# A change to a kernel

A Trainium2 kernel in raw Bass. Each change is traced through the code before it is run; then its result is given, and at the end why.

## The inputs

From the reference program:

~~~python
kernel_name = 'mk_seq_postln_d1_jaxref_r8_12b81b'
~~~

The reference program's inputs, by name, type and shape:

~~~text
L0_attn_x: float32 [16, 512, 128]
L0_attn_W1_q: float32 [64, 256]
L0_attn_W2_q: float32 [64, 256]
L0_attn_W1_k: float32 [64, 128]
L0_attn_W2_k: float32 [64, 128]
L0_attn_Wv: float32 [128, 128]
L0_attn_bv: float32 [128]
L0_attn_Wo: float32 [128, 128]
L0_attn_bo: float32 [128]
L0_ffn_Wg_s: float32 [256, 128]
L0_ffn_Wu_s: float32 [256, 128]
L0_ffn_Wd_s: float32 [128, 256]
L0_ffn_Wg: float32 [8, 256, 128]
L0_ffn_Wu: float32 [8, 256, 128]
L0_ffn_Wd: float32 [8, 128, 256]
L0_ffn_Wr: float32 [8, 128]
L0_ffn_rb: float32 [8]
~~~

## The kernel

This version passes the check below. Parts that the changes do not touch are left out, as marked.

~~~python
import concourse.bass as bass
from concourse import mybir
# ... lines 3 to 8 stand in the diff
AX = mybir.AxisListType
P = 128
T = 512
NT = T // P
H = 16
DH = P // H
# ... lines 15 to 18 left out
SPLIT_UP = 1024.0
SCALE = 6.0 ** -0.5
NE = 8
FF = 256
EPS = 1e-5
UP = 64.0
# ... lines 25 to 29 left out
ROW = P + 2
UNIT = 2 * P
# ... lines 32 to 48 left out
def spread(ap, dim, n):
    shape = list(ap.shape)
    shape[dim] = n
    return ap.broadcast_to(shape)
def block_program(nc, x, x_cols, bo, rb, w_attention, w_experts, out):
    NB = x.shape[0]
    ctx = ExitStack()
    with ctx:
        def sb(name, shape, dt=FP32):
            return ctx.enter_context(nc.sbuf_tensor(name, shape, dt))
        def pb(name, shape, dt=FP32):
            return ctx.enter_context(nc.psum_tensor(name, shape, dt))
        def sem(name):
            return ctx.enter_context(nc.semaphore(name))
        attention = ExitStack()
        ident = sb("ident", [P, P])
        ident16 = sb("ident16", [P, P], FP16)
# ... lines 66 to 69 left out
        w_T = sb("w_T", [P, NX + 1, 2, 6, P], FP16)
        def w_raw(e):
            return w_T[:, e + 1].rearrange("p w k n -> p (w k n)").bitcast(FP32)
        xrow = sb("xrow", [P, 2, NT, 2, ROW])
        slot_i = sb("slot_i", [P, 2, 2, NT], I32)
        w_late = sb("w_late", [P, P + NE + 1])
        w_oT = w_late[:, 0:P]
# ... lines 77 to 83 stand in the diff
        oT = sb("oT", [P, T])
        ysum = sb("ysum", [P, NT, P])
        stats = sb("stats", [P, NT, 6])
        meanvar = sb("meanvar", [P, NT, 2])
        vareps = sb("vareps", [P, NT])
        rstd = sb("rstd", [P, NT])
        x1 = sb("x1", [P, 2, NT, P])
        x1T = sb("x1T", [P, 2, 2, T], FP16)
        wr_T = sb("wr_T", [P, 2, NE], FP16)
# ... lines 93 to 96 left out
        tri = sb("tri", [P, P], FP16)
        ones16 = sb("ones16", [P, P], FP16)
        picks = sb("picks", [P, NT, NE], FP16)
# ... lines 100 to 111 left out
        xT_sh = sb("xT_sh", [P, SLOTS // 2, 2, T], FP16)
        x1_in = sb("x1_in", [P, SLOTS // 2, NT, P])
        NRT = 2 * NB * T // UNIT + NE
        unit_f = sb("unit_f", [P, NRT])
        unit_first = sb("unit_first", [P, NRT])
        unit_i = sb("unit_i", [P, 2, NRT], I32)
        base8 = sb("base8", [P, NE])
        upto8 = sb("upto8", [P, NE, NE])
# ... lines 120 to 126 stand in the diff
        prodB = sb_a("prodB", [P, NT * HH, LINE])
        nrm = sb_a("nrm", [P, NT * HH])
        rs_c = sb_a("rs_c", [P, NT * HH])
        rs_a = sb_a("rs_a", [P, NT * HH])
        rs_b = sb_a("rs_b", [P, NT * HH])
        w_allT = sb_a("w_allT", [P, 4 * P])
        w_prevT = w_allT[:, 3 * P:4 * P]
        bv_cols = sb_a("bv_cols", [P, P])
        feat = sb_a("feat", [P, NT * HH, FEAT], FP16)
        qkT = sb_a("qkT", [P, 2, HP, 2, T], FP16)
        v_aug = sb_a("v_aug", [P, 2, NT, H, 32])
        probs = sb_a("probs", [P, 2, NCHUNK, CHUNK])
# ... lines 139 to 143 left out
        x1T_dram = nc.dram_tensor("x1T_scratch", (NB, P, 2, T), FP16).ap()
        rows_dram = nc.dram_tensor("rows_scratch", (TAIL + UNIT, ROW), FP32).ap()
        z_dram = nc.dram_tensor("z_scratch", (2 * NTOK, P), FP32).ap()
        S = [pb(f"S{i}", [P, CHUNK]) for i in range(2)]
        O = [pb(f"O{i}", [P, T]) for i in range(2)]
        W0 = pb("W0", [P, T])
        W1 = pb("W1", [P, T])
        W = [W0, W1]
        wts_in = sem("wts_in"); consts = sem("consts"); xin_in = [sem("xin_in0"), sem("xin_in1")]
        w_in = sem("w_in"); signs_done = sem("signs_done"); bo_full = sem("bo_full"); bo_read = sem("bo_read")
        xT_in = [sem("xT_in0"), sem("xT_in1")]
        pts_full = sem("pts_full"); pts_read = sem("pts_read"); val_full = sem("val_full"); val_read = sem("val_read")
        prodB_done = sem("prodB_done"); prodB_read = sem("prodB_read")
        feat_done = sem("feat_done"); featT_full = sem("featT_full"); featT_read = sem("featT_read")
        s_full = sem("s_full"); s_exp = sem("s_exp"); masked = sem("masked"); pv_done = sem("pv_done")
        o_read = sem("o_read")
        outT_full = sem("outT_full"); outT_read = sem("outT_read")
        oT_full = sem("oT_full"); oT_read = sem("oT_read")
        y_full = sem("y_full"); y_read = sem("y_read")
# ... lines 163 to 169 stand in the diff
        rows_ready = sem("rows_ready"); rows_out = [sem("rows_out0"), sem("rows_out1")]; mate_done = sem("mate_done"); bv_spread = sem("bv_spread")
        loads = [
            (w_late[:, :], w_attention[:, 4 * P:5 * P + NE + 1]),
            (bo_bc[:, :], bo.partition_broadcast(P)), (rb_bc[:, :], rb.partition_broadcast(P)),
        ]
# ... lines 175 to 181 stand in the diff
            body(0, 0, True, False)
            for b in range(1, PEEL):
                body(b, b % 2, False, False)
            with eng.Fori(PEEL // 2, NB // 2 - 1) as i:
                body(2 * i, 0, False, False)
                body(2 * i + 1, 1, False, False)
            body(NB - 2, 0, False, False)
            body(NB - 1, 1, False, True)
        def routes(b):
            return not (isinstance(b, int) and b < 2)
        def sends(b):
            return not (isinstance(b, int) and b < 3)
        def sent_before(b):
            return not (isinstance(b, int) and b < 4)
        def ahead(b):
            return not (isinstance(b, int) and b + 2 >= NB)
        def weights_at(b, k):
            places = ([(0, 3)] if NX % 2 else []) + [(c, g) for c in range(PEEL) for g in (1, 2)]
            return sorted(places).index((b, k)) if isinstance(b, int) and (b, k) in places else None
        assert NX == 2 * PEEL + 1
        def dispatch(pool, c, par, tiles, choices=(0, 1)):
            if tiles[0] == 0 and choices[0] == 0:
                pool.wait_ge(rows_ready, c + 1)
                pool.wait_ge(rows_copied, c + 1)
                pool.sem_inc(parted, 1)
            for t in tiles:
                for k in choices:
                    pool.indirect_dma_start(
                        out=rows_dram, in_=xrow[:, par, t, k, :], in_offset=None,
                        out_offset=bass.IndirectOffsetOnAxis(ap=slot_i[:, par, k, t:t + 1], axis=0),
                        bounds_check=TAIL - 1, oob_is_err=False).then_inc(rows_out[par], 16)
        def products(dst, many, one):
# ... lines 214 to 216 left out
            for i, l0, n in ((0, 0, 3), (1, 3, 2), (2, 5, 1)):
                yield d[:, 0, :, l0:l0 + n], q_many[:, :, i + 1:4], spread(q_one[:, :, i:i + 1], 2, n)
            for j, l0, n in ((1, 0, 1), (2, 1, 2), (3, 3, 3)):
                yield d[:, 1, :, l0:l0 + n], spread(k_many[:, :, j:j + 1], 2, n), k_one[:, :, 0:n]
        NSH = NTOK // UNIT
        ROUND = 14
        NRING = 12
# ... lines 224 to 230 left out
        silu = sb2("silu", [P, 2, 2 * UNIT])
# ... lines 232 to 235 left out
        rows = sb2("rows", [P, NRING, 2, ROW])
# ... lines 237 to 256 left out
        consts2 = sem("consts2"); w_hi = sem("w_hi"); w_lo = sem("w_lo")
        slot_end_done = sem("slot_end_done"); table_done = sem("table_done")
        pads_out = sem("pads_out")
        sh_in = [sem(f"sh_in{r}") for r in range(SLOTS // 2)]
        rt_in = [sem(f"rt_in{r}") for r in range(NRING)]
        xT2_full = sem("xT2_full"); xT2_read = sem("xT2_read")
        gu_full = sem("gu_full"); gate_silu = sem("gate_silu"); hid_done = sem("hid_done"); hi_done = sem("hi_done")
        lo_done = sem("lo_done"); down_full = sem("down_full"); acc_done = sem("acc_done")
        y_ready = sem("y_ready"); z_out = [sem(f"z_out{r}") for r in range(NRING)]
        z_in = [sem(f"z_in{r}") for r in range(ZRING)]; zsum_done = sem("zsum_done"); tot_done = sem("tot_done")
        eps_set = sem("eps_set"); stats2_done = sem("stats2_done"); aggr_done = sem("aggr_done")
        var2_done = sem("var2_done"); rstd2_done = sem("rstd2_done"); shift_done = sem("shift_done")
        res_done = sem("res_done"); res_out = [sem(f"res_out{k}") for k in range(4)]
        stats_step = sem("stats_step")
# ... lines 271 to 306 left out
        def _(sp):
# ... lines 308 to 310 left out
            for par in range(2):
                sp.sem_inc(x1_out[par], 16)
# ... lines 313 to 319 left out
            def store_x1(c, par):
                sp.wait_ge(x1_done, c + 1)
                sp.dma_start(x1_dram[bass.ds(c, 1)].rearrange("a (t p) d -> p (a t) d", p=P), x1[:, par])\
                    .then_inc(x1_out[par], 16)
# ... lines 324 to 333 left out
            def load_early(b):
                sp.wait_ge(x1_out[b % 2], 16 * (b // 2 + 1) + 16)
# ... lines 336 to 345 left out
            def shared(i, p):
                if slot_at(p) == 0:
                    first = isinstance(i, int) and i == 0
                    sp.wait_ge(acc_done, 2 * (EARLY // 2 - SLOTS // 2) + 2 if first else number_at(i, p))
# ... lines 350 to 368 left out
            for par in range(2):
                sp.wait_ge(x1T_out[par], 16 * NB // 2 + 16)
                sp.wait_ge(x1_out[par], 16 * NB // 2 + 16)
                sp.wait_ge(rows_out[par], 2 * NT * 16 * NB // 2 + 16)
# ... lines 373 to 403 left out
        def _(pool):
            steps = [0]
            def then_wait(ins):
                steps[0] += 1
                ins.then_inc(pool_step, 1)
# ... lines 409 to 412 left out
            for m in (ident, ident16):
                pool.affine_select(out=m[:, :], in_=m[:, :], compare_op=ALU.not_equal, fill=1.0, base=0,
                                   pattern=[[-1, P]], channel_multiplier=1).then_inc(consts, 1)
            pool.memset(minus_half[:, :], -0.5).then_inc(consts, 1)
            pool.memset(xT[:, :, 0:1], 0.0).then_inc(consts, 1)
            pool.memset(feat[:, :, :], 0.0).then_inc(consts, 1)
            pool.memset(v_aug[:, :, :, :, :], 0.0).then_inc(pool_step, 1)
            pool.wait_ge(pool_step, 3)
            for par in range(2):
                pool.memset(v_aug[:, par, :, :, DH:DH + 1].rearrange("p t h o -> p (t h) o"), 1.0)\
                    .then_inc(consts, 1)
            pool.iota(iota_i[:, :, :], pattern=[[0, NT], [1, NE]], base=-100, channel_multiplier=0)\
# ... lines 425 to 431 stand in the diff
                pool.memset(next_slot[:, e:e + 1], float(e * CAP)).then_inc(consts, 1)
            def line_products(c):
                pool.wait_ge(pts_read, 2 * (c + 1))
                pool.wait_ge(prodB_read, c)
                for dst, many, one in products(prodB, 0, 1):
                    pool.tensor_tensor(dst, many, one, ALU.mult).then_inc(prodB_done, 1)
            def inv_std(c):
                pool.wait_ge(var_done, c + 1)
                pool.tensor_tensor(rstd[:, :], vareps[:, :], minus_half[:, 0:NT], ALU.pow).then_inc(rstd_done, 1)
            def mask(b, g, chunks=range(NCHUNK)):
                for c in chunks:
                    pool.wait_ge(s_exp, NCHUNK * HP * b + NCHUNK * g + c + 1)
                    pool.sem_inc(parted, 1)
                    for first, step in SQUARES[c]:
                        v = probs[:, g % 2, c, :].rearrange("p (n k) -> p n k", k=P)[:, first::step, :]
# ... lines 447 to 449 left out
            pool.memset(pad_rows[:, :, 0:P + 1], 0.0).then_inc(pad_done, 1)
            pool.memset(pad_rows[:, :, P + 1:P + 2].bitcast(I32), 2 * NTOK).then_inc(pad_done, 1)
            pool.wait_ge(pad_done, 2)
            for par in range(2):
                pool.dma_start(rows_dram[TAIL + par * P:TAIL + (par + 1) * P], pad_rows[:, par, :])\
                    .then_inc(rows_out[par], 16)
# ... lines 456 to 509 left out
            def routed(i, p):
                q = slot_at(p)
                pool.wait_ge(y_ready, number_at(i, p) + 1)
                pool.sem_inc(parted, 1)
# ... lines 514 to 519 left out
            def sum_choices(b, slot, i):
                pool.wait_ge(z_in[slot], 32 * (i + 1))
                pool.tensor_tensor(z[:, slot, 0], z[:, slot, 0], z[:, slot, 1], ALU.add).then_inc(zsum_done, 1)
# ... lines 523 to 536 left out
        def _(pe):
            pe.wait_ge(consts, 4)
            def loads_of(c, par):
                return 16 * (c // 2 + 1) if isinstance(c, int) else 16 * ((c - par) // 2 + 1)
            def project_points(c, par, half):
# ... lines 542 to 546 left out
                for j in range(2):
# ... lines 548 to 550 left out
                    mm = pe.matmul(w[:, 2 * j * P:2 * (j + 1) * P].rearrange("p (a n) -> p a n", a=2)[:, :, 0:H * 4],
                                   xT[:, par, t * P:(t + 1) * P], w_prevT.rearrange("p (a n) -> p a n", a=2),
                                   start=False, stop=True, skip_group_check=True)
                mm.then_inc(pts_full, 1)
            def project_values(c, par):
                pe.wait_ge(pts_read, 2 * (c + 1))
                for t in range(NT):
                    mm = pe.matmul(W0[:, t * P:(t + 1) * P], xT[:, par, 1 + t * P:1 + (t + 1) * P], w_allT[:, 2 * P:3 * P],
                                   start=True, stop=True)
                mm.then_inc(val_full, 1)
            def transpose_feat(c, g):
# ... lines 562 to 566 left out
                for s in range(2):
                    for t in range(NT):
                        first = s * NT * H + t * H + 4 * g
                        mm = pe.transpose(w[:, s, t * P:(t + 1) * P],
                                          feat[:, first:first + 4, :].rearrange("p h f -> p (h f)"), ident16[:, :])
                mm.then_inc(featT_full, 1)
# ... lines 573 to 578 left out
            def scores(b, par, g, chunks):
                for c in chunks:
# ... lines 581 to 585 left out
                    for (j, kb), (cc, col) in PIECES.items():
                        if cc == c:
# ... lines 588 to 591 left out
                            mm = pe.matmul(S[(g + c) % 2][:, col:col + T - kb * P], k, q, start=True, stop=True)
                            if (j, kb) in BANK_MATE.values():
                                mm.then_inc(mate_done, 1)
                    mm.then_inc(s_full, 1)
            def weigh(b, par, g, blocks):
                n = HP * b + g
                if blocks[0] == 0:
                    pe.wait_ge(masked, NMASK * (n + 1))
                    if not (isinstance(n, int) and n < 2):
                        pe.wait_ge(o_read, n - 1)
                for kb in blocks:
                    for j in range(4):
                        c, col = PIECES[(j, kb)]
                        mm = pe.matmul(O[g % 2][32 * j:32 * j + 32, kb * P:T], v_aug[:, par, kb, 4 * g + j, :],
                                       probs[:, g % 2, c, col:col + T - kb * P], start=(kb == 0), stop=(kb == NT - 1),
                                       skip_group_check=True)
                if blocks[-1] == NT - 1:
                    mm.then_inc(pv_done, 1)
            def transpose_out(c, t, after):
                if t == 0:
                    pe.wait_ge(o_read, HP * (c + 1))
                    pe.wait_ge(pts_read, 2 * (c + 3) if after else 2 * NB)
                    if isinstance(c, int) and c == NB - 1:
                        pe.wait_ge(rank_read, NB - 1)
                    elif not (isinstance(c, int) and c < 2):
                        pe.wait_ge(rank_read, c)
                elif t == 1:
                    if after:
                        pe.wait_ge(val_read, c + 3)
                    else:
                        pe.wait_ge(featT_read, HP * NB)
                        pe.wait_ge(y_read, c)
                elif t > 1:
                    pe.wait_ge(outT_read, NT * c + t - 1)
                for g in range(HP):
                    mm = pe.transpose(W[(t + 1) % 2][:, g * P:(g + 1) * P], oT_raw[:, g, t * P:(t + 1) * P], ident[:, :])
                mm.then_inc(outT_full, 1)
            def transpose_o(c):
                pe.wait_ge(outT_read, NT * (c + 1))
                for t in range(NT):
# ... lines 632 to 640 stand in the diff
            project_points(0, 0, 1)
            project_values(0, 0)
            pe.wait_ge(bv_spread, 1)
            pe.matmul(W1[:, 0:P], bv_cols[:, :], w_oT, start=True, stop=True).then_inc(bo_full, 1)
            pe.wait_ge(consts, CONSTS)
            pe.wait_ge(bo_read, 1)
# ... lines 647 to 649 left out
            def transpose_x1(c, par, ranked, read, last=False):
                pe.wait_ge(split_done, c + 1)
# ... lines 652 to 655 left out
                halves = xrow[:, par, :, 0, 0:P].bitcast(FP16)
                w = W1[:, :].bitcast(FP16).rearrange("p (s n) -> p s n", s=2)
                for s in range(2):
                    for t in range(NT):
                        mm = pe.transpose(w[:, s, t * P:(t + 1) * P], halves[:, t, s * P:(s + 1) * P], ident16[:, :])
                mm.then_inc(x1T_full, 1)
            def router(c, par):
                pe.wait_ge(x1T_read, c + 1)
                for t in range(NT):
                    for n, (a, w) in enumerate(((0, 0), (0, 1), (1, 0))):
                        mm = pe.matmul(W1[:, t * NE:(t + 1) * NE], x1T[:, par, a, t * P:(t + 1) * P], wr_T[:, w, :],
                                       start=(n == 0), stop=(n == 2))
                mm.then_inc(logit_full, 1)
            def ranks(c, read=None):
                pe.wait_ge(picks_done, c + 1)
                if read is None and not (isinstance(c, int) and c > NB - 5):
# ... lines 672 to 675 left out
                pe.matmul(W1[:, 0:NT * NE], tri[:, :], picks[:, :, :].rearrange("p t e -> p (t e)"), start=True,
                          stop=False, skip_group_check=True)
                for t in range(NT):
                    n = NT - t
                    src = spread(picks[:, t:t + 1, :], 1, n)
                    mm = pe.matmul(W1[:, (t + 1) * NE:(NT + 1) * NE].rearrange("p (n e) -> p n e", n=n), ones16[:, :],
                                   src, start=False, stop=(t == NT - 1), skip_group_check=True)
                mm.then_inc(rank_full, 1)
            def body(b, par, first, last):
# ... lines 685 to 740 left out
                if not last:
                    if not first:
                        pe.wait_ge(y_read, b)
# ... lines 744 to 754 left out
            def gate_up(u, r, xT, e):
                if not (isinstance(u, int) and u < 2):
                    pe.wait_ge(hid_done, u - 1)
                for k in range(4):
                    for n, (a, w) in enumerate(((0, 0), (1, 0), (0, 1))):
                        mm = pe.matmul(S[r % 2][:, k * UNIT:(k + 1) * UNIT], weights(e, w, k), xT[:, a, :],
                                       start=(n == 0), stop=(n == 2))
                mm.then_inc(gu_full, 1)
# ... lines 763 to 766 left out
            def down(u, r, e):
                pe.wait_ge(lo_done, u + 1)
                par = r % 2
                for a in range(2):
                    n = 0
                    for k in range(2):
                        for h, w in ((0, 0), (0, 1), (1, 0)):
                            mm = pe.matmul(O[par][:, a * P:(a + 1) * P],
# ... lines 775 to 777 left out
                mm.then_inc(down_full, 1)
            def transposes(n, q, i):
# ... lines 780 to 783 left out
                for s in range(2):
                    for a in range(2):
                        src = rows[:, q, a, s * P // 2:(s + 1) * P // 2].bitcast(FP16)
                        mm = pe.transpose(w[:, s, a * P:(a + 1) * P], src, ident16[:, :])
                mm.then_inc(xT2_full, 1)
# ... lines 789 to 876 left out
        def _(act):
# ... lines 878 to 884 left out
            def copy_values(c, par):
                act.wait_ge(val_full, c + 1)
                act.copy(v_aug[:, par, :, :, 0:DH].rearrange("p t h d -> p (t h) d"),
                         W0[:, :].rearrange("p (n d) -> p n d", d=DH)).then_inc(val_read, 1)
            def exps(b, g, chunks):
                for c in chunks:
                    n = HP * b + g
                    act.wait_ge(s_full, NCHUNK * n + c + 1)
                    if c == 0 and not (isinstance(n, int) and n < 2):
                        act.wait_ge(pv_done, n - 1)
                    act.activation(probs[:, g % 2, c, :], S[(g + c) % 2][:, :], ACT.Exp,
                                   scale=-SCALE / SPLIT_UP ** 2).then_inc(s_exp, 1)
# ... lines 897 to 899 left out
                    act.wait_ge(outT_full, NT * b)
                act.copy(oT_raw[:, g, :], O[g % 2][:, :]).then_inc(o_read, 1)
            def copy_oT(c):
                act.wait_ge(oT_full, c + 1)
                act.copy(oT[:, :], W0[:, :]).then_inc(oT_read, 1)
            def copy_x1T(c, par):
# ... lines 906 to 911 stand in the diff
            def tanh_logits(c):
                act.wait_ge(logit_read, c + 1)
                act.activation(rt["prob"][:, :, :], rt["logit"][:, :, :], ACT.Tanh, scale=0.5).then_inc(tanh_done, 1)
            def load_columns(c, par):
                if not (isinstance(c, int) and c < 2):
                    act.wait_ge(val_full, c - 1)
                act.dma_start(xT[:, par, 1:T + 1], x_cols[bass.ds(c, 1)].rearrange("a p n -> p (a n)"))\
# ... lines 919 to 925 stand in the diff
            load_columns(1, 1)
            load_x(0, 0)
            load_x(1, 1)
            copy_points(0, 0)
            copy_points(0, 1)
            act.wait_ge(consts, CONSTS)
            copy_values(0, 0)
            def raise_weights(b, k):
                e = weights_at(b, k)
                if e is not None:
                    act.wait_ge(w2_in[e], 16)
                    act.wait_ge(w_lo, e)
                    act.activation(w_T[:, e, 0].rearrange("p k n -> p (k n)"), w_raw(e), ACT.Copy, scale=UP)\
                        .then_inc(w_hi, 1)
# ... lines 940 to 946 stand in the diff
                exps(b, 0, (1,))
                if not last:
                    copy_points(b + 1, 1)
                exps(b, 0, (2, 3))
                if not first:
                    copy_out(b - 1, 3)
# ... lines 953 to 959 stand in the diff
                    copy_oT(b - 1)
                exps(b, 2, (0,))
                if routes(b):
                    copy_x1T(b - 2, par)
                exps(b, 2, (1, 2, 3))
                if routes(b):
# ... lines 966 to 968 left out
                exps(b, 2, (4,))
                exps(b, 3, (0, 1))
                if routes(b):
                    tanh_logits(b - 2)
                exps(b, 3, (2, 3))
                raise_weights(b, 2)
                copy_out(b, 2)
                exps(b, 3, (4,))
# ... lines 977 to 980 left out
            def send(i, p):
# ... lines 982 to 984 left out
                for a in range(2):
                    ins = act.activation(y[:, q, a, :], O[p % 2][:, a * P:(a + 1) * P], ACT.Copy,
                                         scale=rows[:, q, a, P:P + 1])
                ins.then_inc(y_ready, 1)
            def gate(u, r):
                act.wait_ge(gu_full, u + 1)
                if not (isinstance(u, int) and u < 2):
                    act.wait_ge(hid_done, u - 1)
                act.activation(silu[:, r % 2, :], S[r % 2][:, 0:2 * UNIT], ACT.Silu, scale=1.0 / UP ** 2)\
# ... lines 994 to 1028 left out
            def pair(p, r, i):
                act.wait_ge(shift_done, p + 1)
                for h in range(2):
                    b = 2 * p + h
                    if not (isinstance(p, int) and p < 2):
                        act.wait_ge(res_out[2 * r + h], 16 * i)
                    for t in range(NT):
                        src = acc[:, bass.ds(NT * b + t, 1), :].rearrange("p o d -> p (o d)")
                        c = NT * h + t
                        ins = act.activation(res[:, r, c, :], src, ACT.Identity, scale=rstd2[:, r, c:c + 1],
                                             bias=shift2[:, r, c:c + 1])
                    ins.then_inc(res_done, 1)
            over_pairs(act, pair)
        @block.vector
        def _(dve):
            base, count = [0], [0]
            def chain(ins):
                ins.then_inc(dve_step, 1)
# ... lines 1047 to 1050 left out
            for cols in (both[:, :, 0, :, 1], both[:, :, 1, :, 0],
                         w_prevT.rearrange("p (s h c) -> p s h c", s=2, c=4)[:, :, :, 1]):
                dve.tensor_scalar(cols, cols, -1.0, None, ALU.mult).then_inc(signs_done, 1)
            def spread_bias():
                dve.wait_ge(wts_in, 16 * len(loads))
                dve.tensor_copy(bv_cols[:, :], spread(bv_col, 1, P)).then_inc(bv_spread, 1)
            def small_constants():
                dve.wait_ge(consts, CONSTS)
                dve.tensor_scalar(wr_T[:, 0, :], wr_cols, UP, None, ALU.mult).then_inc(rank_read, 1)
                dve.tensor_copy(iota_e[:, :, :], iota_i[:, :, :])
                dve.tensor_copy(rb4[:, :, :], spread(rb_bc[:, :].rearrange("p (o e) -> p o e", o=1), 1, NT))
                dve.wait_ge(rank_read, 1)
                dve.scalar_tensor_tensor(out=wr_T[:, 1, :], in0=wr_cols, scalar=UP, in1=wr_T[:, 0, :], op0=ALU.mult,
# ... lines 1064 to 1069 stand in the diff
                    ins = dve.tensor_tensor(dst, many, one, ALU.mult)
                chain(ins)
            def subtract_terms(c):
                dve.wait_ge(prodB_done, NPROD * (c + 1))
                chain(dve.tensor_tensor(prodA[:, :, :], prodA[:, :, :], prodB[:, :, :], ALU.subtract))
            def square_lines():
                chain(dve.tensor_tensor(prodB[:, :, :], prodA[:, :, :], prodA[:, :, :], ALU.mult))
            def sum_squares():
                chain(dve.tensor_reduce(nrm[:, :], prodB[:, :, :], AX.X, ALU.add))
            def inverse_norms():
                chain(dve.tensor_scalar(nrm[:, :], nrm[:, :], 1e-24, None, ALU.max))
                chain(dve.tensor_scalar(rs_a[:, :].bitcast(I32), nrm[:, :].bitcast(I32), -0.5, ROOT_SEED,
                                        ALU.mult, ALU.add))
                def error():
                    chain(dve.tensor_tensor(rs_b[:, :], rs_a[:, :], rs_a[:, :], ALU.mult))
                    chain(dve.tensor_tensor(rs_b[:, :], rs_b[:, :], nrm[:, :], ALU.mult))
                error()
                chain(dve.scalar_tensor_tensor(out=rs_a[:, :], in0=rs_b[:, :], scalar=-ROOT_FIRST, in1=rs_a[:, :],
                                               op0=ALU.add, op1=ALU.mult))
                error()
                chain(dve.scalar_tensor_tensor(out=rs_c[:, :], in0=rs_b[:, :], scalar=-10.0 / 3.0 * ROOT_GAIN ** 2,
                                               in1=rs_b[:, :], op0=ALU.add, op1=ALU.mult))
                chain(dve.scalar_tensor_tensor(out=rs_a[:, :], in0=rs_c[:, :], scalar=5.0 * ROOT_GAIN ** 4,
                                               in1=rs_a[:, :], op0=ALU.add, op1=ALU.mult))
            def write_features(c):
                rs = spread(rs_a[:, :].rearrange("p (h o) -> p h o", o=1), 2, LINE)
                chain(dve.scalar_tensor_tensor(out=prodB[:, :, :], in0=prodA[:, :, :], scalar=SPLIT_UP * ROOT_SCALE, in1=rs,
                                               op0=ALU.mult, op1=ALU.mult))
                dve.wait_ge(featT_full, HP * c)
                chain(dve.tensor_copy(feat[:, :, 0:LINE], prodB[:, :, :]))
                dve.tensor_tensor(feat[:, :, LINE:2 * LINE], prodB[:, :, :], feat[:, :, 0:LINE], ALU.subtract)\
# ... lines 1101 to 1106 left out
            def copy_feat(c, par, g):
                dve.wait_ge(featT_full, HP * c + g + 1)
                dve.tensor_copy(qkT[:, par, g, :, :].rearrange("p s n -> p (s n)"),
                                W[(g + 1) % 2][:, :].bitcast(FP16)).then_inc(featT_read, 1)
            def normalise(c, t):
                dve.wait_ge(outT_full, NT * c + t + 1)
                w = W[(t + 1) % 2][:, :].rearrange("p (h n) -> p h n", n=32)
                chain(dve.reciprocal(rden[:, t, :].rearrange("p (h o) -> p h o", o=1), w[:, :, DH:DH + 1]))
                dve.tensor_tensor(o_tok[:, t, :].rearrange("p (h d) -> p h d", d=DH), w[:, :, 0:DH],
                                  spread(rden[:, t, :].rearrange("p (h o) -> p h o", o=1), 2, DH), ALU.mult)\
# ... lines 1117 to 1124 stand in the diff
                for t in range(NT):
                    ins = dve.bn_stats(stats[:, t, :], ysum[:, t, :])
                chain(ins)
                dve.sem_inc(parted, 1)
                for t in range(NT):
# ... lines 1130 to 1135 stand in the diff
                for t in range(NT):
                    ins = dve.tensor_scalar(x1[:, par, t, :], ysum[:, t, :], meanvar[:, t, 0:1], rstd[:, t:t + 1],
                                            ALU.subtract, ALU.mult)
                ins.then_inc(x1_done, 1)
            def split(c, par):
                dve.wait_ge(x1_done, c + 1)
                dve.wait_ge(rows_out[par], 2 * NT * 16 * ((c - par) // 2) + 16)
                h = xrow[:, par, :, 0, 0:P].bitcast(FP16)
                chain(dve.tensor_scalar(h[:, :, 0:P], x1[:, par, :, :], UP, None, ALU.mult))
                dve.scalar_tensor_tensor(out=h[:, :, P:2 * P], in0=x1[:, par, :, :], scalar=UP,
                                         in1=h[:, :, 0:P], op0=ALU.mult, op1=ALU.subtract).then_inc(split_done, 1)
            def read_logits(c):
                dve.wait_ge(logit_full, c + 1)
                dve.scalar_tensor_tensor(out=rt["logit"][:, :, :], in0=W1[:, 0:NT * NE].rearrange("p (t e) -> p t e", t=NT),
                                         scalar=1.0 / UP ** 2, in1=rb4[:, :, :], op0=ALU.mult, op1=ALU.add)\
# ... lines 1151 to 1155 left out
            def pick(c, k):
                prob, eq, cand, rest = (rt[n][:, :, :] for n in ("prob", "eq", "cand", "rest"))
                if k == 0:
                    dve.wait_ge(tanh_done, c + 1)
                    chain(dve.tensor_scalar(prob, prob, 0.5, 0.5, ALU.mult, ALU.add))
                for src in ((prob, rest)[k],):
                    if k:
                        chain(dve.scalar_tensor_tensor(out=rest, in0=one[:, 0], scalar=-4.0, in1=prob, op0=ALU.mult,
                                                       op1=ALU.add))
                    chain(dve.tensor_reduce(rmax[:, k, :], src, AX.X, ALU.max))
                    chain(dve.tensor_tensor(eq, src, per_expert(rmax[:, k, :]), ALU.is_equal))
                    chain(dve.tensor_tensor(cand, eq, iota_e[:, :, :], ALU.mult))
                    chain(dve.tensor_reduce(rmin[:, :], cand, AX.X, ALU.min))
                    chain(dve.tensor_tensor(one[:, k], cand, per_expert(rmin[:, :]), ALU.is_equal))
                if k:
                    dve.tensor_tensor(picks[:, :, :], one[:, 0], one[:, 1], ALU.add).then_inc(picks_done, 1)
            def note_picks(c, par):
                tail = xrow[:, par].rearrange("p t k w -> p k t w")
                dve.tensor_scalar(tail[:, :, :, P], rmax[:, :, :], 1.0 / (UP * H_UP), None, ALU.mult)
                chain(dve.tensor_copy(tail[:, :, :, P + 1].bitcast(I32), place_i[:, :, :]))
                dve.tensor_scalar(place_i[:, :, :], place_i[:, :, :], T, None, ALU.add)
            def per_expert(v):
                return spread(v.rearrange("p (t o) -> p t o", o=1), 2, NE)
            def slots(c, par):
                dve.wait_ge(rank_full, c + 1)
                slot = rt["slot"][:, :, :]
                chain(dve.tensor_tensor(slot, W1[:, 0:NT * NE].rearrange("p (t e) -> p t e", t=NT),
                                        spread(next_slot[:, :].rearrange("p (o e) -> p o e", o=1), 1, NT), ALU.add))
                dve.tensor_tensor(next_slot[:, :], next_slot[:, :], W1[:, NT * NE:(NT + 1) * NE], ALU.add)\
                    .then_inc(rank_read, 1)
                for k in range(2):
                    ins = dve.tensor_tensor(oneslot[:, k], one[:, k], slot, ALU.mult)
# ... lines 1188 to 1198 stand in the diff
            subtract_terms(0)
            square_lines()
            sum_squares()
            inverse_norms()
# ... lines 1203 to 1215 stand in the diff
                    slots(b - 3, 1 - par)
                if not first:
                    normalise(b - 1, 0)
                    normalise(b - 1, 1)
                if not last:
                    subtract_terms(b + 1)
                if not last:
                    square_lines()
                if not first:
                    normalise(b - 1, 2)
                    normalise(b - 1, 3)
# ... lines 1227 to 1233 stand in the diff
                if routes(b) and not last:
                    read_logits(b - 2)
                if not first:
                    residual(b - 1, 1 - par)
                if last:
                    variance(NB - 2)
                    read_logits(NB - 3)
                    norm_out(NB - 2, 0)
                    split(NB - 2, 0)
                    choose(NB - 3, 1)
                    read_logits(NB - 2)
                    slots(NB - 3, 1)
                    choose(NB - 2, 0)
                if not last:
                    for g in range(HP):
                        copy_feat(b + 1, 1 - par, g)
# ... lines 1250 to 1257 stand in the diff
                if e is not None:
                    dve.wait_ge(w_hi, e + 1)
# ... lines 1260 to 1266 stand in the diff
                body(b, b % 2, False, False)
            start = base[0]
            with dve.Fori(PEEL // 2, NB // 2 - 1) as i:
                base[0] = start + (i - PEEL // 2) * (2 * per)
                body(2 * i, 0, False, False)
                assert count[0] == per, count[0]
                body(2 * i + 1, 1, False, False)
                assert count[0] == per
            base[0] = start + (NB // 2 - 1 - PEEL // 2) * 2 * per
# ... lines 1276 to 1278 left out
            def number_units():
# ... lines 1280 to 1282 left out
                chain(dve.tensor_tensor(sch["count"][:, :], next_slot[:, :], base8[:, :], ALU.subtract))
# ... lines 1284 to 1286 left out
                dve.tensor_scalar(sch["gap"][:, :], sch["units"][:, :], -float(UNIT), float(CAP), ALU.mult, ALU.add)
                chain(dve.tensor_tensor(sch_sum[:, :, :], upto8[:, :, :],
                                        spread(sch["units"][:, :].rearrange("p (o e) -> p o e", o=1), 1, NE), ALU.mult))
                chain(dve.tensor_reduce(sch["end"][:, :], sch_sum[:, :, :], AX.X, ALU.add))
            def compare_units():
                end, gap = (spread(sch[n][:, :].rearrange("p (o e) -> p o e", o=1), 1, NRT) for n in ("end", "gap"))
                u = spread(unit_f[:, :].rearrange("p (u o) -> p u o", o=1), 2, NE)
                chain(dve.tensor_tensor(past[:, 0], u, end, ALU.is_ge))
                chain(dve.tensor_tensor(past[:, 1], past[:, 0], gap, ALU.mult))
            def place_units():
                dve.tensor_reduce(unit_expert[:, :], past[:, 0], AX.X, ALU.add)
                chain(dve.tensor_reduce(unit_gap[:, :], past[:, 1], AX.X, ALU.add))
                chain(dve.tensor_tensor(unit_gap[:, :], unit_gap[:, :], unit_first[:, :], ALU.add))
                dve.tensor_scalar(unit_row[:, :], unit_gap[:, :], float(TAIL), None, ALU.min)
                chain(dve.scalar_tensor_tensor(out=turn_parts[:, :, :],
                                               in0=unit_expert[:, :].rearrange("p (i r) -> p i r", r=TURN),
                                               scalar=float(NE - 1),
                                               in1=spread(powers[:, :].rearrange("p (o r) -> p o r", o=1), 1, NRT // TURN),
                                               op0=ALU.min, op1=ALU.mult))
                chain(dve.tensor_reduce(turn_f[:, :], turn_parts[:, :, :], AX.X, ALU.add))
                dve.tensor_copy(turn_experts[:, :], turn_f[:, :]).then_inc(table_done, 1)
            def copy_xT(n, q, i):
                dve.wait_ge(xT2_full, n + 1)
                if not (isinstance(n, int) and n < 2):
# ... lines 1311 to 1314 left out
            def add_shared(u, m, r, slot, half):
                dve.wait_ge(down_full, u + 1)
                dst = acc[:, bass.ds(2 * m, 2), :] if not isinstance(m, int) else acc[:, 2 * m:2 * m + 2, :]
                dve.scalar_tensor_tensor(out=dst.rearrange("p a d -> p (a d)"), in0=O[r % 2][:, 0:UNIT],
                                         scalar=1.0 / (UP * H_UP), in1=x1_in[:, slot, 2 * half:2 * half + 2].rearrange("p a d -> p (a d)"),
                                         op0=ALU.mult, op1=ALU.add).then_inc(acc_done, 1)
# ... lines 1321 to 1388 left out
            def add_routed(b, slot):
                dve.wait_ge(zsum_done, b + 1)
                batch = acc[:, bass.ds(NT * b, NT), :]
                dve.tensor_tensor(batch, batch, z[:, slot, 0], ALU.add).then_inc(tot_done, 1)
            def statistics(b, h):
                dve.wait_ge(tot_done, b + 1)
                dve.sem_inc(parted, 1)
                for t in range(NT):
                    src = acc[:, bass.ds(NT * b + t, 1), :].rearrange("p o d -> p (o d)")
                    ins = dve.bn_stats(stats2[:, NT * h + t, :], src)
                ins.then_inc(stats2_done, 1)
            def aggregate(b, r, h):
                dve.wait_ge(stats2_done, b + 1)
                dve.sem_inc(parted, 1)
                for t in range(NT * h, NT * (h + 1)):
                    ins = dve.bn_aggr(meanvar2[:, r, t, :], stats2[:, t, :])
                ins.then_inc(aggr_done, 1)
            def shift_pair(p, r):
                dve.wait_ge(rstd2_done, p + 1)
                dve.scalar_tensor_tensor(out=shift2[:, r, :], in0=meanvar2[:, r, :, 0], scalar=-1.0, in1=rstd2[:, r, :],
                                         op0=ALU.mult, op1=ALU.mult).then_inc(shift_done, 1)
            def pair(p, r, i):
# ... lines 1411 to 1419 left out
                dve.tensor_tensor(vareps2[:, r, :], meanvar2[:, r, :, 1], eps8[:, :], ALU.add).then_inc(var2_done, 1)
# ... lines 1421 to 1458 left out
~~~

## The check

Each version is built for the chip and then run in the instruction-level simulator with its race detector on. The run must end, and the outputs must be finite and agree with the reference within bounds. A version can fail by a data race, a semaphore race, a deadlock, NaN or inf, wrong values, a read of memory that it has not written, or a refusal by the build. The simulator fills memory that was never written with NaN and refuses most reads of bytes that still belong to an earlier tile.

## Change 1, to the kernel above

~~~diff
--- before.py
+++ after.py
@@ -3,6 +3,7 @@
 from contextlib import ExitStack
 FP32 = mybir.dt.float32
 FP16 = mybir.dt.float16
+BF16 = mybir.dt.bfloat16
 I32 = mybir.dt.int32
 ALU = mybir.AluOpType
 ACT = mybir.ActivationFunctionType
@@ -77,7 +78,11 @@
         wr_cols = w_late[:, P:P + NE]
         bv_col = w_late[:, P + NE:P + NE + 1]
         bo_bc = sb("bo_bc", [P, P])
-        xres = sb("xres", [P, 2, NT, P])
+        x_in = sb("x_in", [P, 2, NT, P])
+        bo_rest = sb("bo_rest", [P, P])
+        bo_parts = sb("bo_parts", [P, P], BF16)
+        shares = sb("shares", [P, P], BF16)
+        nmr = sb("nmr", [P, NT])
         oT_raw = sb("oT_raw", [P, HP, T])
         rden = sb("rden", [P, NT, H])
         o_tok = sb("o_tok", [P, NT, P])
@@ -120,7 +125,6 @@
         powers = sb("powers", [P, 6])
         def sb_a(name, shape, dt=FP32):
             return attention.enter_context(nc.sbuf_tensor(name, shape, dt))
-        x_in = sb_a("x_in", [P, 2, NT, P])
         xT = sb_a("xT", [P, 2, T + 1])
         p12 = sb_a("p12", [P, 2, 2, NT, H, 4])
         prodA = sb_a("prodA", [P, NT * HH, LINE])
@@ -163,7 +167,7 @@
         var_done = sem("var_done"); rstd_done = sem("rstd_done")
         x1_done = sem("x1_done"); x1_out = [sem("x1_out0"), sem("x1_out1")]
         dve_step = sem("dve_step"); pool_step = sem("pool_step")
-        xres_done = sem("xres_done"); parted = sem("parted"); pad_done = sem("pad_done"); split_done = sem("split_done"); rows_copied = sem("rows_copied")
+        bo_split = sem("bo_split"); nmr_done = sem("nmr_done"); rows_hi = sem("rows_hi"); parted = sem("parted"); pad_done = sem("pad_done"); split_done = sem("split_done"); rows_copied = sem("rows_copied")
         x1T_full = sem("x1T_full"); x1T_read = sem("x1T_read"); x1T_out = [sem("x1T_out0"), sem("x1T_out1")]
         logit_full = sem("logit_full"); logit_read = sem("logit_read"); tanh_done = sem("tanh_done")
         picks_done = sem("picks_done"); rank_full = sem("rank_full"); rank_read = sem("rank_read")
@@ -175,7 +179,7 @@
         w2_in = [sem(f"w2_in{e}") for e in range(NX)]
         NMASK = sum(len(v) for v in SQUARES.values())
         NPROD = 6
-        CONSTS = 11 + NE
+        CONSTS = 12 + NE
         CONSTS2 = 9 + NE
         PEEL = 4
         def over_batches(eng, body):
@@ -425,7 +429,8 @@
                 .then_inc(consts, 1)
             pool.iota(place_i[:, :, :], pattern=[[NTOK, 2], [P, NT]], base=0, channel_multiplier=1).then_inc(consts, 1)
             pool.memset(ones16[:, :], 1.0).then_inc(consts, 1)
-            pool.wait_ge(consts, 10)
+            pool.memset(shares[:, :], 1.0 / 32).then_inc(consts, 1)
+            pool.wait_ge(consts, 11)
             pool.affine_select(out=tri[:, :], in_=ones16[:, :], compare_op=ALU.is_gt, fill=0.0, base=0,
                                pattern=[[1, P]], channel_multiplier=-1).then_inc(consts, 1)
             for e in range(NE):
@@ -632,9 +637,15 @@
                     mm = pe.transpose(W0[:, t * P:(t + 1) * P], o_tok[:, t, :], ident[:, :])
                 mm.then_inc(oT_full, 1)
             def project_out(c):
+                if isinstance(c, int) and c == 0:
+                    pe.wait_ge(bo_split, 6)
                 pe.wait_ge(oT_read, c + 1)
+                pe.matmul(W0[:, :].rearrange("p (t n) -> p t n", t=NT), shares[0:96, :],
+                          spread(bo_parts[0:96, :].rearrange("p (o n) -> p o n", o=1), 1, NT), start=True, stop=False,
+                          skip_group_check=True)
                 for t in range(NT):
-                    mm = pe.matmul(W0[:, t * P:(t + 1) * P], oT[:, t * P:(t + 1) * P], w_oT, start=True, stop=True)
+                    mm = pe.matmul(W0[:, t * P:(t + 1) * P], oT[:, t * P:(t + 1) * P], w_oT, start=False, stop=True,
+                                   skip_group_check=True)
                 mm.then_inc(y_full, 1)
             pe.wait_ge(signs_done, 3)
             project_points(0, 0, 0)
@@ -906,6 +917,18 @@
                 act.wait_ge(x1T_full, c + 1)
                 act.wait_ge(x1T_out[par], 16 * ((c - par) // 2) + 16)
                 act.copy(x1T[:, par].rearrange("p s n -> p (s n)"), W1[:, :].bitcast(FP16)).then_inc(x1T_read, 1)
+            def norm_rows(c, par):
+                act.wait_ge(nmr_done, c + 1)
+                act.wait_ge(x1_out[par], 16 * ((c - par) // 2) + 16)
+                for t in range(NT):
+                    ins = act.activation(x1[:, par, t, :], ysum[:, t, :], ACT.Identity, scale=rstd[:, t:t + 1],
+                                         bias=nmr[:, t:t + 1])
+                ins.then_inc(x1_done, 1)
+            def high_rows(c, par):
+                act.wait_ge(x1_done, c + 1)
+                act.wait_ge(rows_out[par], 2 * NT * 16 * ((c - par) // 2) + 16)
+                act.activation(xrow[:, par, :, 0, 0:P].bitcast(FP16)[:, :, 0:P], x1[:, par, :, :], ACT.Copy, scale=UP)\
+                    .then_inc(rows_hi, 1)
             def copy_rows(c, par):
                 act.wait_ge(split_done, c + 1)
                 act.copy(xrow[:, par, :, 1, 0:P], xrow[:, par, :, 0, 0:P]).then_inc(rows_copied, 1)
@@ -919,7 +942,7 @@
                     .then_inc(xT_in[par], 16)
             def load_x(c, par):
                 if not (isinstance(c, int) and c < 2):
-                    act.wait_ge(xres_done, c - 1)
+                    act.wait_ge(y_read, c - 1)
                 act.dma_start(x_in[:, par], x[bass.ds(c, 1)].rearrange("a (t p) d -> p (a t) d", p=P))\
                     .then_inc(xin_in[par], 16)
             load_columns(0, 0)
@@ -940,7 +963,8 @@
             def body(b, par, first, last):
                 if ahead(b):
                     load_columns(b + 2, par)
-                    load_x(b + 2, par)
+                if not first and not isinstance(b, int) or isinstance(b, int) and b >= 2:
+                    load_x(b, par)
                 exps(b, 0, (0,))
                 if not last:
                     copy_points(b + 1, 0)
@@ -953,7 +977,13 @@
                 exps(b, 0, (4,))
                 if not last:
                     copy_values(b + 1, 1 - par)
-                exps(b, 1, (0, 1, 2, 3))
+                exps(b, 1, (0, 1))
+                if routes(b):
+                    norm_rows(b - 2, par)
+                exps(b, 1, (2,))
+                if routes(b):
+                    high_rows(b - 2, par)
+                exps(b, 1, (3,))
                 copy_out(b, 0)
                 exps(b, 1, (4,))
                 if not first:
@@ -1064,6 +1094,17 @@
                                          op1=ALU.subtract)
                 dve.wait_ge(bo_full, 1)
                 dve.tensor_tensor(bo_bc[:, :], W1[:, 0:P], bo_bc[:, :], ALU.add).then_inc(bo_read, 1)
+                dve.wait_ge(bo_read, 1)
+                dve.tensor_copy(bo_parts[:, :], bo_bc[:, :]).then_inc(bo_split, 1)
+                dve.wait_ge(bo_split, 1)
+                dve.tensor_tensor(bo_rest[:, :], bo_bc[:, :], bo_parts[:, :], ALU.subtract).then_inc(bo_split, 1)
+                dve.wait_ge(bo_split, 2)
+                for rows in (slice(32, 64), slice(64, 96)):
+                    dve.tensor_copy(bo_parts[rows, :], bo_rest[rows, :]).then_inc(bo_split, 1)
+                dve.wait_ge(bo_split, 4)
+                dve.tensor_tensor(bo_rest[64:96, :], bo_rest[64:96, :], bo_parts[64:96, :], ALU.subtract).then_inc(bo_split, 1)
+                dve.wait_ge(bo_split, 5)
+                dve.tensor_copy(bo_parts[64:96, :], bo_rest[64:96, :]).then_inc(bo_split, 1)
             def line_terms(c):
                 dve.wait_ge(pts_read, 2 * (c + 1))
                 for dst, many, one in products(prodA, 1, 0):
@@ -1117,8 +1158,9 @@
                     .then_inc(outT_read, 1)
             def residual(c, par):
                 dve.wait_ge(y_full, c + 1)
-                dve.wait_ge(xres_done, c + 1)
-                dve.tensor_tensor(ysum[:, :, :], W0[:, :].rearrange("p (t n) -> p t n", t=NT), xres[:, par, :, :],
+                dve.wait_ge(x1_done, c)
+                dve.wait_ge(xin_in[par], 16 * (c // 2 + 1) if isinstance(c, int) else 16 * ((c - par) // 2 + 1))
+                dve.tensor_tensor(ysum[:, :, :], W0[:, :].rearrange("p (t n) -> p t n", t=NT), x_in[:, par, :, :],
                                   ALU.add).then_inc(y_read, 1)
             def variance(c):
                 dve.wait_ge(y_read, c + 1)
@@ -1130,6 +1172,15 @@
                     ins = dve.bn_aggr(meanvar[:, t, :], stats[:, t, :])
                 chain(ins)
                 dve.tensor_scalar(vareps[:, :], meanvar[:, :, 1], EPS, None, ALU.add).then_inc(var_done, 1)
+            def shift_mean(c):
+                dve.wait_ge(rstd_done, c + 1)
+                dve.scalar_tensor_tensor(out=nmr[:, :], in0=meanvar[:, :, 0], scalar=-1.0, in1=rstd[:, :],
+                                         op0=ALU.mult, op1=ALU.mult).then_inc(nmr_done, 1)
+            def split_low(c, par):
+                dve.wait_ge(rows_hi, c + 1)
+                h = xrow[:, par, :, 0, 0:P].bitcast(FP16)
+                dve.scalar_tensor_tensor(out=h[:, :, P:2 * P], in0=x1[:, par, :, :], scalar=UP,
+                                         in1=h[:, :, 0:P], op0=ALU.mult, op1=ALU.subtract).then_inc(split_done, 1)
             def norm_out(c, par):
                 dve.wait_ge(rstd_done, c + 1)
                 dve.wait_ge(x1_out[par], 16 * ((c - par) // 2) + 16)
@@ -1188,11 +1239,6 @@
                 chain(ins)
                 chain(dve.tensor_reduce(slot_f[:, :, :], oneslot[:, :, :, :], AX.X, ALU.add))
                 dve.tensor_copy(slot_i[:, par], slot_f[:, :, :]).then_inc(rows_ready, 1)
-            def add_bias(c, par):
-                dve.wait_ge(xin_in[par], 16 * (c // 2 + 1) if isinstance(c, int) else 16 * ((c - par) // 2 + 1))
-                dve.tensor_tensor(xres[:, par, :, :], x_in[:, par, :, :],
-                                  spread(bo_bc[:, :].rearrange("p (o n) -> p o n", o=1), 1, NT), ALU.add)\
-                    .then_inc(xres_done, 1)
             spread_bias()
             line_terms(0)
             small_constants()
@@ -1203,13 +1249,12 @@
             write_features(0)
             for g in range(HP):
                 copy_feat(0, 0, g)
-            add_bias(0, 0)
             def body(b, par, first, last):
                 count[0] = 0
                 if sends(b):
                     choose(b - 3, 1 - par)
                 if routes(b):
-                    norm_out(b - 2, par)
+                    shift_mean(b - 2)
                 if not last:
                     line_terms(b + 1)
                 if sends(b):
@@ -1227,7 +1272,7 @@
                 if not last:
                     sum_squares()
                 if routes(b):
-                    split(b - 2, par)
+                    split_low(b - 2, par)
                 if not last:
                     inverse_norms()
                     write_features(b + 1)
@@ -1250,8 +1295,6 @@
                         lower_weights(b, g)
                         if g == 1 and not first:
                             variance(b - 1)
-                        if g == 2:
-                            add_bias(b + 1, 1 - par)
                 base[0] = base[0] + count[0]
             def lower_weights(b, k):
                 e = weights_at(b, k)
@@ -1260,7 +1303,7 @@
                     dve.scalar_tensor_tensor(out=w_T[:, e, 1].rearrange("p k n -> p (k n)"), in0=w_raw(e), scalar=UP,
                                              in1=w_T[:, e, 0].rearrange("p k n -> p (k n)"), op0=ALU.mult,
                                              op1=ALU.subtract).then_inc(w_lo, 1)
-            per = 4 + (4 + 9 + 2) + 2 + 1 + 13 + 3
+            per = 4 + (4 + 9 + 2) + 2 + 13 + 3
             base[0] = count[0]
             body(0, 0, True, False)
             for b in range(1, PEEL):
~~~

### Trace

1. Hunks in order.
- BF16 alias.
- `xres` goes. `x_in` moves to the lasting allocations, with new `bo_rest`, `bo_parts`, `shares`, `nmr`. The `sb_a` copy of `x_in` goes.
- Semaphore `xres_done` goes; `bo_split`, `nmr_done`, `rows_hi` come.
- `CONSTS` becomes 12+NE. Pool memsets `shares` and waits for 11.
- PE `project_out`: a bias matmul into W0, then four accumulating ones.
- ACT: `norm_rows`, `high_rows`, a later `load_x`, a split exps(b,1).
- DVE: bias splitting, `residual` from `x_in`, `shift_mean`, `split_low`; `add_bias` goes; `per` drops by 1.

2. Constants. Is 11 right? The increments before tri are 2 selects, minus_half, xT, feat, 2 v_aug, iota_i, place_i, ones16, shares: 11. Tri makes 12, and NE slots follow. PE passes `pe.wait_ge(consts, CONSTS)` before the batches, so `shares` is written before its first read.

3. Bias values. `bo_bc` after `bo_read` holds the same row on every partition, because `bv_cols` is spread and `bo` is partition-broadcast. `bo_parts` rows 0:32 hold the high bf16 part. `bo_rest` is the remainder after wait 1. Rows 32:64 and 64:96 take bf16 of it (counts 3, 4). After wait 4 rows 64:96 of the rest lose that middle part (5), and after wait 5 they are rounded into `bo_parts` (6). Each RAW has a semaphore wait between its instructions. With weight 1/32 over 32 identical rows per part, K=96 sums high+middle+low, close to fp32. Input pairs start in one quadrant (0/0 or 64/64), so nothing there is illegal for DVE.

4. Bias matmul. Stationary is [96,128] bf16, moving is [96,4,128] with a zero step, and the output is [128,4,128] fp32: 512 columns, one bank. The start flag clears the bank's bits, and this matmul then sets them on all 512 columns. The four fp32 matmuls with `start=False` each add on their own 128 columns. Is W0 free? It follows `pe.wait_ge(oT_read, c + 1)`, as before. For c=0 `pe.wait_ge(bo_split, 6)` covers `bo_parts`. Can that wait hang? DVE's part needs `bo_full`, which PE issues before the batches. It does not.

5. `x_in` reuse. Load 2 in body 2 waits y_read>=1, so residual(0) has read slot 0. In a middle body b, `load_x(b, par)` waits b-1, which residual(b-2) supplies in DVE body b-1. The last, NB-1, is an int >=2 and loads too. The condition skips 0 and 1, which were loaded before. residual(c) waits xin_in 16, 16, 32, 32, ..., and the next increment on that semaphore follows its own y_read, so no different increment can meet the wait. Circular wait? residual(b-2) needs ACT's copy_oT(b-2) and norm_rows(b-3), both in ACT body b-1, before the load in body b.

6. `ysum`. Now ACT reads it, so can residual overwrite too early? residual(b-1) waits x1_done>=b-1, which needs norm_rows(b-2) complete. For c=0 the wait is 0; for c=1, in body 2, norm_rows(0) supplies 1. At the end ACT supplies NB-2 counts (c=0..NB-3); residual(NB-2) waits NB-2, then norm_out(NB-2) on DVE makes NB-1. The two incrementing engines are therefore ordered.

7. `nmr`, `rstd`, `meanvar`, `vareps`. shift_mean(b-2) waits `rstd_done`, and ACT waits `nmr_done`. Next rstd write: Pool's inv_std(b-1) waits for variance(b-1), which is after residual(b-1), hence after norm_rows(b-2). The next nmr write is in body b+1, also later. `vareps` is rewritten after DVE passed rstd_done, so Pool's read is over. `meanvar` is read by shift_mean and rewritten later on DVE, whose queue is strict FIFO, with `chain` waits between. The value is x*rstd - mean*rstd, the same normalisation.

8. `x1`. norm_rows(c) overwrites c-2's rows. Readers are SP's store (waited through `x1_out`), high_rows on ACT (`rows_hi` reached DVE, whose `split_done` ACT then waited in copy_rows), and split_low(c-2), covered by that same `split_done` wait. high_rows waits x1_done c+1 for its own engine's write, which is the needed semaphore.

9. `xrow` and removed waits. DVE's `split` waited `rows_out`; that now sits in high_rows. Do note_picks(c) (tail columns) and slots(c) (`slot_i`) stay behind dispatch(c-2)? split_low(c) waits rows_hi c+1, and both come later on DVE, so the order carries over. PE's reading of the old halves ended before copy_x1T(c-2) passed `x1T_full` on ACT. split_low takes ACT's rounded half after `rows_hi`. Values are unchanged.

10. Step count. The only chain removed from the steady body is the one in `split`; `norm_out`, `shift_mean`, `split_low` and `add_bias` have none. So `per` falls by 1, and the assert holds. The last body uses `split` with its chain, and its count is not asserted.

11. Deadlock on ACT. norm_rows(b-2) in exps(b,1) needs variance(b-2) (body b-1), Pool's inv_std, and shift_mean after choose(b-3), whose tanh is in ACT body b-1. DVE needs no later ACT work for it. high_rows needs dispatch(b-4), made ready by slots in body b-1. Pool's body order is left out: were inv_std or that dispatch behind mask(b,1), ACT would hang, but no printed line shows it.

12. Space. Lasting bytes change by -4096 (xres) +4096 (x_in) +512+256+256+16 = +1040 per partition. The attention overlay shrinks by 4096. The total cannot be formed. Later-phase buffers now overlay other attention tensors, and their handoff is left out.

13. Weighing. The riskiest new access is ACT's read of `ysum`, closed by `dve.wait_ge(x1_done, c)`. The `rows_out` order is carried by `dve.wait_ge(rows_hi, c + 1)`. No printed line gives a fault. What remains is a hang through Pool's unseen order, then overlay or space. The forecast is a pass.

Verdict before the run: it passes the check (chance of passing: 79 in 100).

### Result

The version passed the check.

## Why change 1 passed

A near version failed with a data race:

~~~text
RaceCondition: Single-core race (core 0)
WRITE(silu) without proper synchronization with prior op WRITE(x_in) that updates xin_in1 to 128, but this WRITE only waited on xin_in1 >= 112. The prior op is SDMA packets on HWDGE queue of Activation (qActDynamicHW) engines 0,1,2,3,4,5,6,7,8,9,10,11,12,13,14,15 (#31 on engine 0).
Prior Instruction I-10699 : ACT DMACopy wait:S[y_read]>=14 out=[dt.float32@x_in_set+512:[[1024, 128], [128, 4], [1, 128]]] in=[dt.float32@in_L0_attn_x_set+983040:[[128, 128], [16384, 4], [1, 128]]] queue=qActDynamicHW mode=Copy oob_is_err=True cce_op=AluOpType.bypass single_packet=False ant_dge_precooked=True  update:S[xin_in1]+=16
[cut]
~~~

From that version to this one:

~~~diff
--- before.py
+++ after.py
@@ -79,4 +79,5 @@
         bv_col = w_late[:, P + NE:P + NE + 1]
         bo_bc = sb("bo_bc", [P, P])
+        x_in = sb("x_in", [P, 2, NT, P])
         bo_rest = sb("bo_rest", [P, P])
         bo_parts = sb("bo_parts", [P, P], BF16)
@@ -125,5 +126,4 @@
         def sb_a(name, shape, dt=FP32):
             return attention.enter_context(nc.sbuf_tensor(name, shape, dt))
-        x_in = sb_a("x_in", [P, 2, NT, P])
         xT = sb_a("xT", [P, 2, T + 1])
         p12 = sb_a("p12", [P, 2, 2, NT, H, 4])
~~~

The weak place is the end of life of `x_in`. In the kernel before the change it lay in the `attention` stack. `add_bias(b + 1, 1 - par)` consumed each load one body ahead, so the last load was waited for in body NB-2. Now `load_x(b, par)` issues the last load in the last body, and only `residual(NB - 1, ...)` waits for it, after that batch's output projection.

The near version kept `x_in = sb_a(...)`. Its message shows this late load: ACT's DMA into slot 1 waits for `y_read` >= 14, the c-1 of batch 15, and brings `xin_in1` to 128. The write of `silu` was ordered only with `xin_in1` >= 112, the load before it. `silu` therefore took over bytes that the DMA could still be writing. ACT issued both, but a DMA is complete only at its full semaphore count; issue order does not provide that, as the Trainium skill's DMA page on completion order states.

In the passing version `x_in = sb("x_in", [P, 2, NT, P])` is a lasting allocation, so no later buffer gets its bytes, and `residual`'s wait on `xin_in[par]` suffices. That `residual`'s late read of `x_in` would also have met `silu` is likely, but not run.

On a chip. No chip run of this version is shown, and a pass in the simulator leaves that open.

The trace in hindsight. The forecast was right. Steps 5 and 6 decided it for use inside the loop: the waits on `y_read`, `xin_in` and `x1_done` order load, add and normalisation. The recounts agree: 11 constants before `tri`, 1040 lasting bytes, `per` down by 1, and NB-2 counts of `x1_done` from ACT. The gap is that step 5 never follows the last load past the loop, and step 12 counts the move of `x_in` only as bytes, without naming the lasting allocation as the protection. Step 13 puts the greatest risk on `ysum` instead. The pass settles, for the simulator, the doubts in steps 11 and 12 about Pool's order, the overlay and space, which rested on left-out lines.

To carry over. When a change moves a buffer's load and last read later, towards the end of a phase, check whether its allocation is released for the next phase, and whether the first write of the new owner waits for the last DMA's full count.
